# A change to a kernel

A Trainium2 kernel in raw Bass. Each change is traced through the code before it is run; then its result is given, and at the end why.

## The inputs

From the reference program:

~~~python
kernel_name = 'mk_flamingo_gated_d4_seqx_r8_97fbf6'
~~~

The reference program's inputs, by name, type and shape:

~~~text
x: float32 [2, 512, 128]
ctx_1024: float32 [2, 77, 128]
mask_1x1xSxS2_bk1: bool [1, 1, 512, 77]
mask_BxSx1_ik1: int32 [2, 512, 1]
g_xattn: float32 [4]
g_ffn: float32 [4]
L0_xattn_Wq: float32 [128, 128]
L0_xattn_Wk: float32 [128, 128]
L0_xattn_Wv: float32 [128, 128]
L0_xattn_Wp: float32 [128, 128]
L0_xattn_bp: float32 [128]
L0_xattn_lq1: float32 [4]
L0_xattn_lk1: float32 [4]
L0_xattn_lq2: float32 [4]
L0_xattn_lk2: float32 [4]
L0_xattn_subln_w: float32 [8]
L0_ffn_router_w: float32 [128, 8]
L0_ffn_w1: float32 [8, 128, 512]
L0_ffn_w2: float32 [8, 512, 128]
L1_xattn_Wq: float32 [128, 128]
L1_xattn_bq: float32 [128]
L1_xattn_Wk: float32 [128, 128]
L1_xattn_bk: float32 [128]
L1_xattn_Wv: float32 [128, 128]
L1_xattn_bv: float32 [128]
L1_xattn_Wo: float32 [128, 128]
L1_xattn_bo: float32 [128]
L1_ffn_W_r: float32 [128, 128]
L1_ffn_W_k: float32 [128, 128]
L1_ffn_W_v: float32 [128, 128]
L1_ffn_mu_r: float32 [128]
L1_ffn_mu_k: float32 [128]
L2_xattn_Wq: float32 [128, 128]
L2_xattn_bq: float32 [128]
L2_xattn_Wk: float32 [128, 128]
L2_xattn_bk: float32 [128]
L2_xattn_Wv: float32 [128, 128]
L2_xattn_bv: float32 [128]
L2_xattn_Wo: float32 [128, 128]
L2_xattn_bo: float32 [128]
L2_ffn_router_w: float32 [8, 128]
L2_ffn_router_bias: float32 [8]
L2_ffn_sw1: float32 [128, 256]
L2_ffn_sw3: float32 [128, 256]
L2_ffn_sw2: float32 [256, 128]
L2_ffn_ew1: float32 [8, 128, 128]
L2_ffn_ew2: float32 [8, 128, 128]
L3_xattn_Wq: float32 [128, 128]
L3_xattn_bq: float32 [128]
L3_xattn_Wk: float32 [128, 128]
L3_xattn_bk: float32 [128]
L3_xattn_Wv: float32 [128, 128]
L3_xattn_bv: float32 [128]
L3_xattn_Wo: float32 [128, 128]
L3_xattn_bo: float32 [128]
L3_ffn_mosa_router_w: float32 [128, 8]
L3_ffn_mosa_wqkv: float32 [128, 8, 192]
L3_ffn_mosa_wo: float32 [512, 128]
L3_ffn_dense_wqkv: float32 [128, 8, 192]
L3_ffn_dense_wo: float32 [512, 128]
~~~

## The kernel

This version passes the check below. Parts that the changes do not touch are left out, as marked.

~~~python
from contextlib import ExitStack
import numpy as np
import concourse.bass as bass
from concourse import mybir
F32 = mybir.dt.float32
I32 = mybir.dt.int32
U8 = mybir.dt.uint8
ALU = mybir.AluOpType
ACT = mybir.ActivationFunctionType
AX = mybir.AxisListType
D = 128
B = 2
T = 512
N = B * T
NT = N // 128
TB = T // 128
# ... lines 17 to 30 left out
NHD = 8
HP = 64
ROT = 32
SEL = T // 8
FIRST_SPARSE = 4
SPARSE = [(0, "columns"), (0, "ranks")]
for _b in range(B):
    SPARSE += [(_b, s) for s in ("gather", "angles", "turn0", "swapped", "qk", "v", "turn1", "scores", "turn2",
# ... lines 39 to 45 left out
def signals(c):
    units = B * c["nsub"]
    parts = units * len(c["chunks"])
    first = B if c["layer"] == 0 else 0
    return dict(q_zeroed=1, keys=1, k_placed=1, values=B, v_placed=B, query=B if c["layer"] == 0 else units, q_placed=units,
                k_built=units, scores=units * TB, max_taken=units * TB, max_rows=units, max_placed=units,
                shifted=parts, probs=parts, weighed=parts, p_masked=parts if c["layer"] == 2 else 0, o_taken=units,
                dens=B, recs=B, rec_bcast=B * c["nsub"] // 2, normed=first, att_raw=first, att_sq=first, rms_ms=first, rms_eps=first, rms_r=first,
                rms_wide=first, rms_bcast=first, att_done=B, projected=B, y_placed=B)
# ... lines 55 to 64 left out
CONST = columns(("ident", 128), ("center", 128), ("tri", 128), ("ones", 128), ("mean", 1),
# ... lines 66 to 68 left out
CONST3 = columns(("causal", 128), ("ropec", 512), ("ropes", 512), ("tab", 256), ("iota64", 64))
# ... lines 70 to 73 left out
def constants():
    c = np.zeros((128, CONST["_"]), np.float32)
    p = np.arange(128)
    def put(name, a):
        lo, hi = CONST[name]
        c[:a.shape[0], lo:hi] = a.reshape(a.shape[0], -1)
    put("ident", np.eye(128))
# ... lines 81 to 101 left out
    def put3(name, a):
        lo, hi = CONST3[name]
        d[:a.shape[0], lo:hi] = a.reshape(a.shape[0], -1)
# ... lines 105 to 107 left out
    ang = (np.arange(T, dtype=np.float32)[:, None] * inv).astype(np.float32)
# ... lines 109 to 111 left out
    put3("ropec", cos2.T)
    put3("ropes", sin2.T)
# ... lines 114 to 122 left out
def build(nc, A, out):
    with ExitStack() as ctx:
        sems = {}
        def S(name):
            if name not in sems:
                sems[name] = ctx.enter_context(nc.semaphore(name))
            return sems[name]
        def sb(name, shape, dt=F32):
            return ctx.enter_context(nc.sbuf_tensor(name, shape, dt))
        PS = ctx.enter_context(nc.psum_tensor("PS", [128, 8, 512], F32))
# ... lines 133 to 146 left out
        sw13 = sb("sw13", [128, 2, 256])
# ... lines 148 to 162 left out
        def C3(name, p0=0, p=128):
            lo, hi = CONST3[name]
            return cst3[p0:p, lo:hi]
# ... lines 166 to 171 left out
        ident = C("ident")
        sq = sb("sq", [128, B, T])
        xc = sb("xc", [128, B, T])
# ... lines 175 to 177 left out
        hp = sb("hp", [128, B, T + 1])
        h = [hp[:, b, 1:T + 1] for b in range(B)]
# ... lines 180 to 190 left out
        PTB = sb("PTB", [128, 8, T])
        QA = PTB[:].rearrange("p (b s) t -> p b s t", b=B)
        mx = sb("mx", [128, B, 4, TB, 8])
        PT = sb("PT", [128, 4, T])
        OT = sb("OT", [128, B, 2, T])
        G = OT[:].rearrange("p b z t -> p b (z t)")
        qf = OT[:, 0]
        den4 = sb("den4", [32, 4, T])
        den = den4[0:8]
        rec = sb("rec", [128, B, TB, 32])
        att = sb("att", [128, B, T])
        rms = sb("rms", [128, B, 64])
        rmsr = sb("rmsr", [128, B, TB, 16])
        yb = sb("yb", [128, B, T])
        keep = wmoe[:, E * F:E * F + 5 * T].rearrange("p (c t) -> p c t", c=5)
        mbias = sb("mbias", [128, TB, SK])
        sm = wmoe[:, 0:4 * 308].rearrange("p (n k) -> p n k", n=2)
        pool_iota = sb("pool_iota", [128, 1024])
# ... lines 209 to 217 left out
        kvm = sb("kvm", [128, B, 128])
        ksh = sb("ksh", [128, B, 16])
        combT = pool_iota
        rt = sb("rt", [128, 10, 64])
        QK = [wmoe[:, 0:4 * T].rearrange("p (j t) -> p j t", j=4),
              wmoe[:, 4 * T:8 * T].rearrange("p (j t) -> p j t", j=4), PTB[:, 4:8]]
        AVT = wmoe[:, 8 * T:16 * T].rearrange("p (b n t) -> p b n t", b=B, n=4)
        GT = [sq[:, 0, :], sq[:, 1, :], xc[:, 0, :], xc[:, 1, :]]
        xg = att[:, 0, :]
        sqk = OT[0:64, 0]
        spv = OT[0:64, 1]
        spp = att[0:64, 1, :]
        spo = yb[0:64, 0, :]
        sdiff = yb[0:64, 1, :]
        sps = sb("sps", [64, 4, 8])
# ... lines 233 to 239 stand in the diff
        block = ctx.enter_context(nc.Block())
        loads = [[("xT", x[:]), ("const", cst[:])],
                 [("wa0", wa0), ("ctx", ctxr[:]), ("cols", cols[:]), ("minus0", keys[32:40, :])],
                 [("rw0", rw0[:]), ("w1", wmoe[:, 0:E * F]), ("w2", wmoe[:, E * F:2 * E * F])],
                 [("rows", rows[:]), ("wa1", wa1), ("wf1", wf1[:])],
                 [("wa2", wa2), ("minus1", keys[64:72, 0:half_]), ("maskr", maskr[:]), ("maskq", maskq[:]),
                  ("mask3", mask3)],
                 [("sw13", sw13[:]), ("sw2", sw2[:]), ("ew1", wlate[:, 0:1024]), ("ew2", wlate[:, 1024:2048])],
                 [("wa3", wa3), ("minus2", keys[64:68, half_:half_ + 16 * SK])],
                 [("const3", cst3[:]), ("wd", wd[:]), ("wod", wod[:]), ("wom", wom[:])],
                 [("wm", wm[:])]]
        lot = {name: n for n, group in enumerate(loads) for name, _ in group}
        @block.sync
        def _(sp):
            for n, group in enumerate(loads):
# ... lines 255 to 258 left out
                for name, dst in group:
                    if name == "minus0":
                        sp.wait_ge(S("pool_set"), 1)
                    shape, src = dst.shape, A[name]
                    if len(shape) == 3:
                        src = src.rearrange("p (a b) -> p a b", a=shape[1])
                    elif len(shape) == 4:
                        src = src.rearrange("p (a b c) -> p a b c", a=shape[1], b=shape[2])
                    sp.dma_start(dst, src).then_inc(S(f"loaded_{n}"), 16)
            for b in range(B):
                sp.wait_ge(S("x_ready"), 2 * 8 + b + 1 - 2)
                sp.dma_start(out[:, b * T:(b + 1) * T], x[:, b * T:(b + 1) * T]).then_inc(S("stored"), 16)
# ... lines 271 to 281 left out
        xb = [x[:, b * T:(b + 1) * T] for b in range(B)]
        @block.tensor
        def _(pe):
            def mm(o, l, r, start=True, stop=True):
                return nc.tensor.matmul(o, l, r, start=start, stop=stop, skip_group_check=True)
            def layernorm(i):
# ... lines 288 to 301 left out
                for b in range(B):
                    k = 2 * i + b + 1
                    pe.wait_ge(S("ln_rstd"), k)
                    for t in range(TB):
                        last = nc.tensor.transpose(PS[:, 2 * b + 1, t * 128:(t + 1) * 128],
                                                   rstd[:, b, t:t + 1].to_broadcast([128, 128]), ident)
                    last.then_inc(S("ln_bcast"), 1)
            def attention(a, i, w, kbias):
# ... lines 310 to 355 left out
                def maxima(u):
# ... lines 357 to 362 left out
                    for t in range(TB):
                        last = nc.tensor.transpose(PS[0:nh, 7, t * 128:(t + 1) * 128], mx[:, b, s, t, 0:nh], ident)
# ... lines 365 to 398 left out
                def dens(b):
                    pe.wait_ge(s_("o_taken"), before(a, "o_taken") + nsub * (b + 1))
                    pe.wait_ge(s_("max_placed"), before(a, "max_placed") + min(nsub * (b + 1) + 1, len(units)))
                    for t in range(TB):
                        for s in range(nsub):
                            at = t * 32 + s * nh
                            last = nc.tensor.transpose(PS[:, 7, at:at + nh], den[0:nh, s, t * 128:(t + 1) * 128],
                                                       ident[0:nh, 0:nh])
                    last.then_inc(s_("dens"), 1)
                def spread(b, z):
                    if z == 0:
                        pe.wait_ge(s_("recs"), before(a, "recs") + b + 1)
                    else:
                        pe.wait_ge(s_("normed"), before(a, "normed") + b + 1)
                    if z == 0:
                        pe.wait_ge(s_("max_placed"), before(a, "max_placed") + placed(b))
                    for t in range(TB):
                        last = nc.tensor.transpose(PS[:, 7, t * 128:(t + 1) * 128],
                                                   xc[:, z, t * 128:(t + 1) * 128], ident)
                    last.then_inc(s_("rec_bcast"), 1)
# ... lines 419 to 425 left out
                def rms_spread(b):
                    pe.wait_ge(s_("rms_wide"), before(a, "rms_wide") + b + 1)
                    pe.wait_ge(s_("max_placed"), before(a, "max_placed") + placed(b))
                    for t in range(TB):
                        last = nc.tensor.transpose(PS[:, 7, t * 128:(t + 1) * 128],
                                                   xc[:, 0, t * 128:(t + 1) * 128], ident)
# ... lines 432 to 435 left out
                def ending(b):
                    yield lambda: dens(b)
                    yield lambda: spread(b, 0)
                    if a == 0:
                        yield lambda: spread(b, 1)
# ... lines 441 to 459 left out
            def moe():
                layernorm(1)
                arrived(pe, "rw0")
                for b in range(B):
                    pe.wait_ge(S("ln_h"), 2 + b + 1)
                    for t in range(TB):
                        n = b * TB + t
                        nc.tensor.transpose(PS[:, 4 + b, t * 128:(t + 1) * 128], h[b][:, t * 128:(t + 1) * 128], ident)
# ... lines 468 to 479 left out
                for t in range(NT):
                    last = nc.tensor.transpose(PS[:, 4 + t // 4, (t % 4) * 128:(t % 4) * 128 + 128],
                                               r8t[:, 5, t:t + 1].to_broadcast([128, 128]), ident)
                last.then_inc(S("moe_slots"), 1)
                for t in range(NT):
                    last = nc.tensor.transpose(PS[:, 6 + t // 4, (t % 4) * 128:(t % 4) * 128 + 128],
                                               r8t[:, 6, t:t + 1].to_broadcast([128, 128]), ident)
# ... lines 487 to 520 left out
            def linear():
# ... lines 522 to 543 left out
                for b in range(B):
                    pe.wait_ge(S("lin_rec"), b + 1)
                    for t in range(TB):
                        last = nc.tensor.transpose(PS[:, 2 * b + 1, t * 128:(t + 1) * 128],
                                                   xc[:, b, t * 128:(t + 1) * 128], ident)
# ... lines 549 to 563 left out
            def experts():
# ... lines 565 to 572 left out
                arrived(pe, "sw13", "sw2", "ew1", "ew2")
                def ups(n):
                    j, b = divmod(n, 2)
# ... lines 576 to 578 left out
                    if j < 2:
                        mm(PS[:, 2 + n % 2, :], sw13[:, 0, j * 128:(j + 1) * 128], h[b]).then_inc(S("ex_up"), 1)
                        mm(PS[:, 4 + n % 2, :], sw13[:, 1, j * 128:(j + 1) * 128], h[b]).then_inc(S("ex_up"), 1)
                    else:
                        e = j - 2
                        mm(PS[:, 2 + n % 2, :], ew1[:, e, :], h[b]).then_inc(S("ex_up"), 1)
                        mm(PS[:, 4 + n % 2, :], ident[:, e:e + 1].to_broadcast([128, 128]),
                           combT[:, b * T:(b + 1) * T]).then_inc(S("ex_up"), 1)
                def downs(n):
                    j, b = divmod(n, 2)
# ... lines 589 to 592 left out
                for n in range(1, 21):
                    if n == 4:
                        pe.wait_ge(S("ex_comb"), 1)
                        for t in range(NT):
                            last = nc.tensor.transpose(PS[0:8, 6 + t // 4, (t % 4) * 128:(t % 4) * 128 + 128],
                                                       rt[:, 9, t * 8:t * 8 + 8], ident)
# ... lines 599 to 603 left out
            def final_layer():
                layernorm(7)
                arrived(pe, "const3", "wd")
                def prepare(r):
                    b, p = divmod(r, 4)
                    for j in range(3):
                        last = mm(PS[:, j, :], wd[:, p * 384 + j * 128:p * 384 + (j + 1) * 128], h[b])
                    last.then_inc(S("d_pair"), 1)
                def router(b):
                    mm(PS[0:8, 4 + b, :], rw0[:, 16:24], h[b]).then_inc(S("sp_router"), 1)
                    for t in range(TB):
                        last = nc.tensor.transpose(PS[:, 6 + b, t * 128:(t + 1) * 128], h[b][:, t * 128:(t + 1) * 128],
                                                   ident)
                    last.then_inc(S("sp_tokens"), 1)
                def values(n):
                    b, t = divmod(n, TB)
# ... lines 620 to 633 stand in the diff
                def maxima(u):
                    pe.wait_ge(S("d_max"), u + 1)
                    for t in range(TB):
                        last = nc.tensor.transpose(PS[0:1, 3, t * 128:(t + 1) * 128], mxd[:, u % 2, t:t + 1], ident)
                    last.then_inc(S("d_max_row"), 1)
                def shifted(u, k):
                    r, z = divmod(u, 2)
                    g = 4 * u + k
                    if k == 0:
                        pe.wait_ge(S("d_max_placed"), u + 1)
                    if g >= 2:
                        pe.wait_ge(S("d_probs"), g - 1)
                    mm(PS[:, 4 + g % 2, k * 128:512], QK[r % 3][:, 2 + z, k * 128:(k + 1) * 128],
                       QK[r % 3][:, z, k * 128:512]).then_inc(S("d_shifted"), 1)
                def weigh(u, k):
                    b, hd = divmod(u, NHD)
                    g = 4 * u + k
# ... lines 651 to 659 stand in the diff
                    if (b, s) == (1, "gather"):
                        pe.wait_ge(S("x_ready"), 2 * 7 + 1)
                    elif s != "columns":
                        pe.wait_ge(S("sp_taken"), made(b, s) - 1 if s != "y" else made(b, "out1"))
                    heads = [slice(hd * 64, hd * 64 + 64) for hd in range(8)]
                    if s == "columns":
                        pe.wait_ge(S("sp_selected"), 1)
                        for t in range(TB):
                            last = nc.tensor.transpose(PS[:, 7, t * 40:t * 40 + 40], wk[:, t * 128:(t + 1) * 128],
                                                       ident[0:40, 0:40])
                    elif s == "ranks":
                        mm(PS[:, 7, 0:64], C("tri"), selT[:, 0, :], stop=False)
                        last = mm(PS[:, 7, 0:64], C("ones"), selT[:, 1, :], start=False)
                    elif s == "gather":
                        pe.wait_ge(S("sp_G"), TB * (b + 1))
                        for t in range(TB):
                            last = mm(PS[:, 7, :], htok[:, b * TB + t, :], PT[:, t, :], start=(t == 0), stop=(t == TB - 1))
                    elif s == "angles":
                        for t in range(TB):
                            last = mm(PS[0:64, 7, :], C3("tab")[:, t * 64:(t + 1) * 64], PT[:, t, :], start=(t == 0),
                                      stop=(t == TB - 1))
                    elif s[:4] == "turn":
                        q = int(s[4:])
                        for t in range(TB):
                            last = nc.tensor.transpose(PS[:, 7, t * 128:(t + 1) * 128], PT[:, t, q * 128:(q + 1) * 128],
                                                       ident)
                    elif s == "swapped":
                        for hd, hs in enumerate(heads):
                            mm(PS[64:128, 7, hd:hd + 1], xg[:, hs], rw0[:, 16 + hd:17 + hd])
                        for hd, hs in enumerate(heads):
                            last = mm(PS[0:64, 7, hs], wm[:, hd * 256 + 128:hd * 256 + 192], xg[:, hs])
                    elif s == "qk":
                        pe.wait_ge(S("sp_gate"), b + 1)
                        for hd, hs in enumerate(heads):
                            last = mm(PS[:, 7, hs], wm[:, hd * 256:hd * 256 + 128], xg[:, hs])
                    elif s == "v":
                        for hd, hs in enumerate(heads):
                            last = mm(PS[0:64, 7, hs], xg[:, hs], wm[:, hd * 256 + 192:hd * 256 + 256])
                    elif s == "scores":
                        pe.wait_ge(S("sp_roped"), b + 1)
                        for hs in heads:
                            last = mm(PS[0:64, 7, hs], sqk[:, 0, hs], sqk[:, 1, hs])
                    elif s == "weights":
                        pe.wait_ge(S("sp_p"), b + 1)
                        for hs in heads:
                            last = nc.tensor.transpose(PS[0:64, 7, hs], spp[:, hs], ident[0:64, 0:64])
                    elif s == "sums":
                        for hs in heads:
                            last = mm(PS[0:64, 7, hs], spv[:, 0, hs], spv[:, 1, hs])
                    elif s in ("out0", "out1"):
                        for j in range(4):
# ... lines 711 to 717 stand in the diff
                            last = mm(PS[:, 7, :], spz[:, q, :], GT[q], start=False, stop=(q == 3))
                    last.then_inc(S("last_y" if s == "y" else "sp_product"), 1)
                NU = B * NHD
                pe.wait_ge(S("ln_h"), 2 * 7 + 1)
                pe.wait_ge(S("ln_act"), 4 * 8)
                prepare(0)
                router(0)
                for n in range(TB):
                    if n == 0:
                        pe.wait_ge(S("sp_htok"), 1)
                    if n >= 2:
                        pe.wait_ge(S("d_v_placed"), n - 1)
                    values(n)
                pe.wait_ge(S("ln_h"), 2 * 7 + 2)
                pe.wait_ge(S("d_v_placed"), TB)
                router(1)
                pe.wait_ge(S("d_raw"), 4)
                pe.wait_ge(S("d_swap"), 4)
# ... lines 736 to 745 left out
                for u in range(NU):
                    r, z = divmod(u, 2)
                    shifted(u, 0)
                    shifted(u, 1)
                    if u + 1 < NU:
                        scores(u + 1)
                    if u == 0:
                        pe.wait_ge(S("d_v_placed"), NT)
                        pe.wait_ge(S("pool_set"), POOL_SET["last"])
                    weigh(u, 0)
                    if u == FIRST_SPARSE:
                        arrived(pe, "wm", "wod", "wom")
                    sparse(*slot(u, 0))
                    weigh(u, 1)
                    shifted(u, 2)
# ... lines 761 to 772 stand in the diff
            linear()
            rwkv()
            attention(1, 4, wa2, "bv2")
            experts()
            attention(2, 6, wa3, "bv3")
            final_layer()
        @block.scalar
        def _(act):
            A_ = nc.scalar.activation
            def layernorm(i):
                for b in range(B):
                    act.wait_ge(S("ln_centered"), 2 * i + b + 1)
                    A_(sq[:, b, :], PS[:, 2 * b, :], ACT.Square).then_inc(S("ln_act"), 1)
                    nc.scalar.copy(xc[:, b, :], PS[:, 2 * b, :]).then_inc(S("ln_act"), 1)
            def attention(a, i, kbias, obias, kfunc, qbias):
                c = ATTN[a]
# ... lines 789 to 791 left out
                for s in range(nsub):
# ... lines 793 to 796 left out
                    else:
                        last = nc.scalar.copy(dst, src)
# ... lines 799 to 801 left out
                for b in range(B):
                    for s in range(nsub):
                        if a == 0:
                            act.wait_ge(s_("query"), before(a, "query") + b + 1)
                            nc.scalar.copy(QA[0:qd, b, s, :],
# ... lines 807 to 813 left out
                def place(u):
                    b, s = units[u]
                    act.wait_ge(s_("max_rows"), before(a, "max_rows") + u + 1)
                    nc.scalar.copy(QA[mr:mr + nh, b, s, :], PS[0:nh, 7, :]).then_inc(s_("max_placed"), 1)
# ... lines 818 to 850 left out
            def moe():
                layernorm(1)
                for b in range(B):
                    act.wait_ge(S("moe_logits"), b + 1)
                    nc.scalar.copy(htok[:, b * TB:(b + 1) * TB, :],
# ... lines 856 to 859 left out
                for k in range(2):
                    nc.scalar.copy(destb[:, k * 512:(k + 1) * 512], PS[:, 4 + k, :]).then_inc(S("moe_bcopied"), 1)
                act.wait_ge(S("moe_slots"), 2)
                for k in range(2):
                    nc.scalar.copy(gateb[:, k * 512:(k + 1) * 512], PS[:, 6 + k, :]).then_inc(S("moe_bcopied"), 1)
# ... lines 865 to 869 left out
            def linear():
                layernorm(2)
                for b in range(B):
                    act.wait_ge(S("lin_num"), b + 1)
                    nc.scalar.copy(yb[:, b, :], PS[:, 2 * b, :]).then_inc(S("lin_numc"), 1)
# ... lines 875 to 885 left out
            def experts():
# ... lines 887 to 889 left out
                for n in range(20):
                    if n == 4:
                        act.wait_ge(S("ex_combT"), 1)
                        for k in range(2):
                            last = nc.scalar.copy(combT[0:8, k * 512:(k + 1) * 512], PS[0:8, 6 + k, :])
# ... lines 895 to 900 left out
            def final_layer():
                layernorm(7)
                def pair(r, j):
# ... lines 904 to 906 left out
                    for z in range(2):
                        nc.scalar.copy(QK[r % 3][0:64, 2 * j + z, :],
                                       PS[64 * z:64 * z + 64, j, :]).then_inc(S("d_raw"), 1)
                def router(b):
                    act.wait_ge(S("sp_router"), b + 1)
                    nc.scalar.copy(wk[32 * b:32 * b + 8, :], PS[0:8, 4 + b, :]).then_inc(S("sp_work"), 1)
                    act.wait_ge(S("sp_tokens"), b + 1)
                    nc.scalar.copy(htok[:, b * TB:(b + 1) * TB, :],
                                   PS[:, 6 + b, :].rearrange("p (t f) -> p t f", t=TB)).then_inc(S("sp_htok"), 1)
                def values(n):
                    act.wait_ge(S("d_values"), n + 1)
                    nc.scalar.copy(VD[n].rearrange("p (q c d) -> p q c d", q=4, c=3)[:, :, 0:3:2, :],
                                   PS[:, 6 + n % 2, :].rearrange("p (q c d) -> p q c d", q=4, c=2)
                                   ).then_inc(S("d_v_placed"), 1)
                def max_row(u):
                    r, z = divmod(u, 2)
                    act.wait_ge(S("d_max_row"), u + 1)
                    nc.scalar.copy(QK[r % 3][64:65, z, :], PS[0:1, 3, :]).then_inc(S("d_max_placed"), 1)
                def sparse(b, s):
                    if s in ("gather", "v", "weights", "sums") or s and s[:4] == "turn":
# ... lines 927 to 929 left out
                        nc.scalar.copy(out, PS[0:p, 7, :]).then_inc(S("sp_taken"), 1)
                    elif s == "qk":
                        act.wait_ge(S("sp_product"), made(b, s))
                        nc.scalar.copy(sqk[:, 0, :], PS[0:64, 7, :])
                        nc.scalar.copy(sqk[:, 1, :], PS[64:128, 7, :]).then_inc(S("sp_taken"), 1)
                    elif s == "swapped":
# ... lines 936 to 940 left out
                NU = B * NHD
# ... lines 942 to 954 left out
                for u in range(NU):
                    r, z = divmod(u, 2)
                    for k in range(4):
                        g = 4 * u + k
                        act.wait_ge(S("d_shifted"), g + 1)
                        if g >= 4:
                            act.wait_ge(S("d_weighed"), g - 3)
                        A_(PTB[:, g % 4, k * 128:512], PS[:, 4 + g % 2, k * 128:512], ACT.Exp,
                           scale=HP ** -0.5).then_inc(S("d_probs"), 1)
                        if k == 1:
                            sparse(*slot(u, 0))
                    if u == 0:
                        act.wait_ge(S("pool_set"), POOL_SET["last"])
                    if u + 1 < NU:
                        max_row(u + 1)
                    sparse(*slot(u, 1))
# ... lines 971 to 976 stand in the diff
            act.wait_ge(S("lam_dots"), 2)
            A_(small[:, 2:4], small[:, 0:2], ACT.Exp).then_inc(S("gates"), 1)
            attention(0, 0, None, "bp", None, None)
            moe()
            linear()
            rwkv()
            attention(1, 4, "bk2", "bo2", ACT.Identity, "bq2")
            experts()
            attention(2, 6, "bk3", "bo3", ACT.Tanh, "bq3")
            final_layer()
        @block.vector
        def _(dve):
            link = Chain(dve, "dve_own")
            v = nc.vector
            def layernorm(i):
                for b in range(B):
# ... lines 993 to 999 left out
            def widen(dst, src, width):
                n = src.shape[2]
                return v.tensor_copy(dst.rearrange("p (t n w) -> p t n w", t=TB, n=n),
                                     src.unsqueeze(3).to_broadcast([128, TB, n, width]))
# ... lines 1004 to 1006 left out
            def attention(a, i, layer):
# ... lines 1008 to 1027 left out
                def maxima(u):
                    b, s = units[u]
                    for t in range(TB):
# ... lines 1031 to 1034 left out
                        if a == 1:
                            dst = sm[:, n % 2, :].rearrange("p (j h k) -> p j h k", j=2, k=SK)
                            for j in range(2):
                                ins = v.tensor_tensor(dst[:, j], src[:, j],
                                                      mbias[:, t, :].unsqueeze(1).to_broadcast([128, 4, SK]), ALU.add)
# ... lines 1040 to 1058 left out
                def reciprocals(b):
                    dve.wait_ge(s_("dens"), before(a, "dens") + b + 1)
                    link(v.reciprocal(rec[:, b, :, 0:nsub * nh],
                                      PS[:, 7, 0:128].rearrange("p (t n) -> p t n", t=TB)[:, :, 0:nsub * nh]))
                    for z in range(nsub // 2):
                        ins = widen(xc[:, z, :], rec[:, b, :, 2 * z * nh:2 * (z + 1) * nh], 64 // nh)
# ... lines 1065 to 1077 left out
                def root(b):
# ... lines 1079 to 1081 left out
                    widen(xc[:, 0, :], rmsr[:, b, :, :], 8).then_inc(s_("rms_wide"), 1)
# ... lines 1083 to 1086 left out
                def add(b):
                    dve.wait_ge(s_("y_placed"), before(a, "y_placed") + b + 1)
                    if a == 2:
                        link(v.tensor_tensor(yb[:, b, :], yb[:, b, :], mask3f[:, b * T:(b + 1) * T], ALU.mult))
# ... lines 1091 to 1107 left out
            def first_max(vals, out_, tmp, m):
                v3 = lambda t: t.rearrange("p (t e) -> p t e", e=8)
                link(v.tensor_reduce(m, v3(vals), AX.X, ALU.max))
                link(v.tensor_tensor(v3(tmp), v3(vals), m.unsqueeze(2).to_broadcast([128, 8, 8]), ALU.is_equal))
                link(v.tensor_tensor(tmp, tmp, C("firstw"), ALU.mult))
                link(v.tensor_reduce(m, v3(tmp), AX.X, ALU.max))
                link(v.tensor_tensor(v3(out_), v3(tmp), m.unsqueeze(2).to_broadcast([128, 8, 8]), ALU.is_equal))
            v3 = lambda t: t.rearrange("p (t e) -> p t e", e=8)
            def moe():
# ... lines 1117 to 1120 left out
                v.tensor_tensor(v3(rt[:, 1, :]), v3(rt[:, 0, :]), r8t[:, 0, :].unsqueeze(2).to_broadcast([128, 8, 8]),
# ... lines 1122 to 1132 left out
                link(v.reciprocal(r8t[:, 6, :], r8t[:, 7, :]))
# ... lines 1134 to 1142 left out
                for t in range(NT):
                    if t >= 2:
                        dve.wait_ge(S("moe_gathered"), t - 1)
                    v.tensor_scalar(G[:, t % 2, :], pool_iota[:], r8t[:, 5, t:t + 1], None,
# ... lines 1147 to 1159 left out
                for b in range(B):
                    link(v.tensor_tensor(yb[:, b, :], gateb[:, b * T:(b + 1) * T], PS[:, 2 + b, :], ALU.mult))
                    residual(b, 4)
            def linear():
# ... lines 1164 to 1170 left out
                v.tensor_tensor(kvm[:], PS[:, 5, 0:256].rearrange("p (b f) -> p b f", b=B),
                                C("block8").unsqueeze(1).to_broadcast([128, B, 128]), ALU.mult)
                v.tensor_tensor(ksh[:], PS[:, 5, 256:288].rearrange("p (b f) -> p b f", b=B),
                                C("head8").unsqueeze(1).to_broadcast([128, B, 16]), ALU.mult).then_inc(S("lin_kvm"), 1)
# ... lines 1175 to 1178 left out
                for b in range(B):
                    dve.wait_ge(S("lin_num"), b + 1)
                    link(v.tensor_scalar(rms[:, b, :], PS[:, 4 + b, 0:64], 1e-8, None, ALU.add))
                    link(v.reciprocal(rmsr[:, b, :, :], rms[:, b, :].rearrange("p (t n) -> p t n", t=TB)))
                    widen(xc[:, b, :], rmsr[:, b, :, :], 8).then_inc(S("lin_rec"), 1)
# ... lines 1184 to 1190 left out
            def rwkv():
                layernorm(3)
                for b in range(B):
                    dve.wait_ge(S("ln_h"), 2 * 3 + b + 1)
                    for mu, dst in ((0, xc), (1, sq)):
                        link(v.tensor_scalar(dst[:, b, :], hp[:, b, 0:T], small[:, 6 + mu:7 + mu], None, ALU.mult))
# ... lines 1197 to 1205 left out
            def experts():
                layernorm(5)
                dve.wait_ge(S("ex_sig"), 1)
                def routing():
# ... lines 1210 to 1217 left out
                    link(v.reciprocal(r8t[:, 3, :], r8t[:, 2, :]))
# ... lines 1219 to 1221 left out
                    link(v.tensor_tensor(v3(rt[:, 4, :]), v3(rt[:, 4, :]),
                                         r8t[:, 3, :].unsqueeze(2).to_broadcast([128, 8, 8]), ALU.mult))
                    link(v.tensor_tensor(v3(rt[:, 2, :]), v3(rt[:, 2, :]),
                                         r8t[:, 4, :].unsqueeze(2).to_broadcast([128, 8, 8]), ALU.mult))
# ... lines 1226 to 1238 left out
            def final_layer():
                v.memset(wk, 0.0).then_inc(S("sp_cleared"), 1)
                layernorm(7)
                def swap(r):
                    dve.wait_ge(S("d_pair"), r + 1)
                    if r >= 1:
                        dve.wait_ge(S("d_roped"), 2 * r)
                    for j in range(4):
                        v.tensor_tensor(den4[:, j, :], PS[32 * j:32 * j + 32, 2, :], C3("ropes", 0, 32),
                                        ALU.mult).then_inc(S("d_swap"), 1)
                def maxima(u):
                    dve.wait_ge(S("d_scores"), u + 1)
                    link(v.tensor_tensor(PS[:, 0:4, 384:512], PS[:, 0:4, 384:512],
                                         C3("causal").unsqueeze(1).to_broadcast([128, 4, 128]), ALU.add))
                    for t in range(TB):
                        ins = v.tensor_reduce(mxd[:, u % 2, t:t + 1], PS[:, t, (3 - t) * 128:512], AX.X, ALU.max)
                    ins.then_inc(S("d_max"), 1)
                def diagonal(u, k):
                    g = 4 * u + k
                    dve.wait_ge(S("d_probs"), g + 1)
                    blk = PTB[:, g % 4, k * 128:(k + 1) * 128]
# ... lines 1260 to 1271 stand in the diff
                    link(v.max(m8[:], wk))
                    link(v.match_replace(wk, m8[:], wk, -BIG))
                def one_hots(b):
                    for t in range(TB):
                        at = t * 16 + b * 8
                        v.tensor_tensor(PT[:, t, :].rearrange("p (h s) -> p h s", h=8),
                                        C3("iota64").unsqueeze(1).to_broadcast([128, 8, 64]),
                                        selT[:, 2, at:at + 8].unsqueeze(2).to_broadcast([128, 8, 64]),
                                        ALU.is_equal).then_inc(S("sp_G"), 1)
                h64 = lambda t: t.rearrange("p (h s) -> p h s", h=8)
                def sparse(b, s):
                    def product():
                        dve.wait_ge(S("sp_product"), made(b, s))
                    if s == "columns":
                        product()
# ... lines 1287 to 1306 left out
                    elif s == "swapped":
# ... lines 1308 to 1311 left out
                    elif s == "qk":
                        dve.wait_ge(S("sp_taken"), made(b, s))
                        link(v.tensor_tensor(sqk[0:32, :, :], sqk[0:32, :, :],
                                             trig[:, 0, :].unsqueeze(1).to_broadcast([32, 2, T]), ALU.mult))
                        v.tensor_tensor(sqk[0:32, :, :], sqk[0:32, :, :], trig[:, 2:4, :],
                                        ALU.add).then_inc(S("sp_roped"), 1)
                    elif s == "scores":
                        product()
                        v.tensor_tensor(h64(sdiff), h64(PS[0:64, 7, :]),
                                        C3("causal", 0, 64)[:, 0:64].unsqueeze(1).to_broadcast([64, 8, 64]),
# ... lines 1322 to 1324 left out
                        v.tensor_tensor(h64(sdiff), h64(sdiff), sps[:, 1, :].unsqueeze(2).to_broadcast([64, 8, 64]),
                                        ALU.subtract).then_inc(S("sp_diff"), 1)
                    elif s == "weights":
# ... lines 1328 to 1331 left out
                        link(v.reciprocal(sps[:, 3, :], sps[:, 3, :]))
                    elif s == "turn3" and b == 0:
                        product()
                        one_hots(1)
                    elif s in ("out0", "out1"):
                        a = int(s[-1])
                        product()
                        for z in range(2):
                            ins = v.tensor_tensor(
                                spz[64 * z:64 * z + 64, 2 * a:2 * a + 2, :],
                                PS[0:64, 7, :].rearrange("p (c z d) -> p c z d", c=2, z=2)[:, :, z, :],
                                sps[:, 3, 4 * a:4 * a + 4].rearrange("p (c z) -> p c z", c=2)[:, :, z].unsqueeze(2)
                                .to_broadcast([64, 2, 128]), ALU.mult)
                        ins.then_inc(S("sp_taken"), 1)
                    elif s == "y":
                        dve.wait_ge(S("last_y"), b + 1)
                        v.scalar_tensor_tensor(xb[b], PS[:, 7, :], tg[:, 7:8], xb[b], ALU.mult,
# ... lines 1349 to 1354 stand in the diff
                    r, z = divmod(u, 2)
                    diagonal(u, 0)
                    diagonal(u, 1)
                    if u + 1 < NU:
                        maxima(u + 1)
                    sparse(*slot(u, 0))
                    diagonal(u, 2)
                    diagonal(u, 3)
# ... lines 1363 to 1375 stand in the diff
            v.tensor_reduce(small[:, 0:1], small[:, 8:12], AX.X, ALU.add).then_inc(S("lam_dots"), 1)
            dve.wait_ge(S("lam_dots"), 1)
            link(v.tensor_tensor(small[:, 8:12], V("lq2"), V("lk2"), ALU.mult))
            v.tensor_reduce(small[:, 1:2], small[:, 8:12], AX.X, ALU.add).then_inc(S("lam_dots"), 1)
            dve.wait_ge(S("gates"), 2)
            link(v.tensor_tensor(small[:, 4:5], small[:, 3:4], small[:, 2:3], ALU.subtract))
            link(v.tensor_scalar(small[:, 4:5], small[:, 4:5], -LAMBDA_INIT, None, ALU.add))
            link(v.tensor_scalar(small[:, 5:6], V("subln"), 1.0 - LAMBDA_INIT, None, ALU.mult))
            link(v.tensor_scalar(small[:, 6:7], V("mur"), -1.0, 1.0, ALU.mult, ALU.add))
            link(v.tensor_scalar(small[:, 7:8], V("muk"), -1.0, 1.0, ALU.mult, ALU.add))
            dve.wait_ge(S("gates"), 2)
            attention(0, 0, 0)
            moe()
            linear()
            rwkv()
            dve.wait_ge(S("pool_set"), POOL_SET["keep"])
# ... lines 1392 to 1397 left out
        def _(pool):
# ... lines 1399 to 1403 left out
            def attention(a, i):
# ... lines 1405 to 1408 left out
                if a == 1:
                    arrived(pool, "minus1")
                g.memset(QA if a == 0 else QA[mr:128, :, 0:nsub], 0.0).then_inc(s_("q_zeroed"), 1)
                pool.wait_ge(s_("q_zeroed"), before(a, "q_zeroed") + 1)
                km = C({0: "kmask4", 1: "kmask8", 2: "kmask16"}[a], qd)
                for b in range(B):
                    for s in range(nsub):
                        g.tensor_tensor(KA[a][0:qd, b, s, :].rearrange("p (n k) -> p n k", k=SK),
                                        kT[0:qd, s, b * SK:(b + 1) * SK].unsqueeze(1).to_broadcast([qd, nh, SK]),
                                        km.unsqueeze(2).to_broadcast([qd, nh, SK]), ALU.mult).then_inc(s_("k_built"), 1)
                layernorm(i)
                if a == 0:
                    for b in range(B):
                        pool.wait_ge(s_("rms_eps"), before(a, "rms_eps") + b + 1)
                        g.tensor_tensor(rmsr[:, b, :, :], rms[:, b, :].rearrange("p (t n) -> p t n", t=TB),
                                        mhalf[:].rearrange("p (t n) -> p t n", t=TB), ALU.pow).then_inc(s_("rms_r"), 1)
# ... lines 1425 to 1437 stand in the diff
                pool.wait_ge(S("d_roped"), 2)
                pool.wait_ge(S("pool_set"), POOL_SET["slots"] + 2)
                for ones in (keys[:, 0:6 * 768], mask3f[:, 0:768], ctxf[:, 0:768]):
                    g.memset(ones.rearrange("p (n d) -> p n d", d=192)[:, :, 64:128], 1.0).then_inc(S("pool_set"), 1)
                pool.wait_ge(S("pool_set"), POOL_SET["last"])
                for r in range(1, B * NHD // 2):
                    rope(r)
            g.memset(keys[:, :], 0.0).then_inc(S("pool_set"), 1)
            g.memset(mhalf[:], -0.5).then_inc(S("pool_set"), 1)
            g.memset(hp[:, :, 0:1], 0.0).then_inc(S("pool_set"), 1)
            pool.wait_ge(S("pool_set"), 3)
            arrived(pool, "const")
            for a, one, nh in ((0, "vone8", 8), (2, "vone16", 4)):
                for b in range(B):
                    for z in range(2):
                        last = g.tensor_copy(VA[a][:, b, z, :, 64:64 + nh], C(one).rearrange("p (c n) -> p c n", n=nh))
                        last.then_inc(S("pool_set"), 1)
            attention(0, 0)
            g.iota(pool_iota[:], [[1, 1024]], base=0, channel_multiplier=0,
# ... lines 1457 to 1468 left out
            for q in range(2):
                g.memset(QK[q][64:128, 0:2, :], 0.0).then_inc(S("pool_set"), 1)
                g.memset(QK[q][64:128, 2:4, :], -1.0).then_inc(S("pool_set"), 1)
            attention(2, 6)
            final_layer()
def layout(i):
    f = np.float32
    A = {}
    A["xT"] = i["x"].reshape(N, D).T
# ... lines 1478 to 1481 left out
    for l, o in ((0, "Wp"), (1, "Wo"), (2, "Wo"), (3, "Wo")):
        A[f"wa{l}"] = pack(*(i[f"L{l}_xattn_{n}"].T for n in ("Wq", "Wk", "Wv", o)))
    A["wf1"] = pack(*(i[f"L1_ffn_{n}"].T for n in ("W_r", "W_k", "W_v")))
    A["rw0"] = pack(i["L0_ffn_router_w"], i["L2_ffn_router_w"].T, i["L3_ffn_mosa_router_w"])
    A["w1"] = i["L0_ffn_w1"].transpose(1, 0, 2).reshape(D, -1)
    A["w2"] = i["L0_ffn_w2"].reshape(E, 4, 128, D).transpose(2, 0, 1, 3).reshape(128, -1)
    A["sw13"] = pack(i["L2_ffn_sw1"], i["L2_ffn_sw3"])
# ... lines 1489 to 1491 left out
    swapped = np.r_[ROT // 2:ROT, 0:ROT // 2]
# ... lines 1493 to 1495 left out
    for p in range(0, NHD, 2):
        parts += [q[:, p], q[:, p + 1], k[:, p], k[:, p + 1], q[:, p][:, swapped], q[:, p + 1][:, swapped],
                  k[:, p][:, swapped], k[:, p + 1][:, swapped]]
# ... lines 1499 to 1501 left out
    A["wm"] = pack(*(t for n in range(8) for t in (q[:, n], k[:, n], q[:, n][:, swapped], k[:, n][:, swapped], v[:, n])))
# ... lines 1503 to 1505 left out
    def put(name, a):
        lo, hi = COLS[name]
        cols[:a.shape[0], lo:hi] = a
# ... lines 1509 to 1515 left out
    for l in (2, 3):
        put(f"bq{l}", i[f"L{l}_xattn_bq"].reshape(2, 64).T)
        put(f"bk{l}", i[f"L{l}_xattn_bk"].reshape(2, 64).T)
# ... lines 1519 to 1521 left out
    m = i["mask_1x1xSxS2_bk1"].reshape(T, SK)
    A["maskr"] = m.T[np.arange(5 * 128) % SK].reshape(5, 128, T).transpose(1, 0, 2).reshape(128, -1)
# ... lines 1524 to 1527 left out
def kernel(**inputs):
# ... lines 1529 to 1532 left out
    A = {k: nc.dram_tensor(k + "_dram", a.shape, mybir.dt.from_np(a.dtype), kind="ExternalInput").ap()
# ... lines 1534 to 1538 left out
    return np.ascontiguousarray(y.T).reshape(B, T, D)
~~~

## The check

Each version is built for the chip and then run in the instruction-level simulator with its race detector on. The run must end, and the outputs must be finite and agree with the reference within bounds. A version can fail by a data race, a semaphore race, a deadlock, NaN or inf, wrong values, a read of memory that it has not written, or a refusal by the build. The simulator fills memory that was never written with NaN and refuses most reads of bytes that still belong to an earlier tile.

## Change 1, to the kernel above

~~~diff
--- before.py
+++ after.py
@@ -233,7 +233,9 @@
         trig = wa[0:32].rearrange("p n a d -> p n (a d)")
         spz = rt[:, 0:8, :].rearrange("p (q a) c -> p q (a c)", q=4)
         mxd = sb("mxd", [128, 2, TB])
-        recd = pool_iota[:, 0:T]
+        recd = sb("recd", [128, TB, 2])
+        dend = pool_iota[:].rearrange("p (r t) -> p r t", r=2)
+        wide = sw13[:].rearrange("p a t -> p (a t)")
         wk = yb[0:40, 0, :]
         m8 = sb("m8", [40, 8])
         selT = sb("selT", [128, 3, 64])
@@ -620,14 +622,17 @@
                     mm(PS[:, 6 + n % 2, :], h[b][:, t * 128:(t + 1) * 128], wd[:, 1536:2048]).then_inc(S("d_values"), 1)
                 def scores(u):
                     r, z = divmod(u, 2)
-                    if z == 0:
+                    if u == 0:
+                        pe.wait_ge(S("d_first"), 2)
+                    else:
                         pe.wait_ge(S("d_roped"), 2 * (r + 1))
-                    if u > 0:
                         pe.wait_ge(S("d_max"), u)
                     for t in reversed(range(TB)):
                         if t == TB - 2:
                             pe.wait_ge(S("d_swap"), 4 * min(r + 2, NU // 2))
                             pe.wait_ge(S("d_raw"), 4 * min(r + 2, NU // 2))
+                            if z == 0 and r >= 2:
+                                pe.wait_ge(S("d_normed"), r - 1)
                         last = mm(PS[:, t, (3 - t) * 128:512], QK[r % 3][0:64, z, t * 128:(t + 1) * 128],
                                   QK[r % 3][0:64, 2 + z, 0:(t + 1) * 128])
                     last.then_inc(S("d_scores"), 1)
@@ -651,9 +656,21 @@
                     pe.wait_ge(S("d_masked"), g + 1)
                     if k == 0 and u > 0:
                         pe.wait_ge(S("d_taken"), u)
+                        pe.wait_ge(S("d_den"), u)
                     at = hd // 2 * 192 + hd % 2 * 64
                     mm(PS[:, 6, k * 128:512], VD[b * TB + k][:, at:at + 128], PTB[:, g % 4, k * 128:512],
                        start=(k == 0), stop=(k == 3)).then_inc(S("d_weighed"), 1)
+                def dens(p):
+                    if p == NU // 2 - 1:
+                        pe.wait_ge(S("d_den"), NU)
+                    for t in range(TB):
+                        last = mm(PS[:, 0, 2 * t:2 * t + 2], dend[:, p % 2, t * 128:(t + 1) * 128], ident[:, 0:128:64])
+                    last.then_inc(S("d_dens"), 1)
+                def spread(p):
+                    pe.wait_ge(S("d_wide"), p + 1)
+                    for t in range(TB):
+                        last = nc.tensor.transpose(PS[:, 1, t * 128:(t + 1) * 128], wide[:, t * 128:(t + 1) * 128], ident)
+                    last.then_inc(S("d_spread"), 1)
                 def sparse(b, s):
                     if s is None:
                         return
@@ -711,7 +728,7 @@
                             hd = 4 * int(s[-1]) + j
                             last = mm(PS[0:64, 7, j * 128:(j + 1) * 128], spo[:, heads[hd]], wom[:, hd, :])
                     elif s == "y":
-                        pe.wait_ge(S("d_taken"), NHD * (b + 1))
+                        pe.wait_ge(S("d_normed"), NHD // 2 * (b + 1))
                         for q in range(4):
                             mm(PS[:, 7, :], wod[:, q, :], AVT[:, b, q, :], start=(q == 0), stop=False)
                         for q in range(4):
@@ -761,12 +778,19 @@
                     shifted(u, 3)
                     if u + 1 < NU:
                         maxima(u + 1)
+                    if z == 1 and r > 0:
+                        dens(r - 1)
                     sparse(*slot(u, 1))
                     if z == 0 and r + 2 < NU // 2:
                         prepare(r + 2)
                     weigh(u, 2)
                     weigh(u, 3)
+                    if z == 1 and r > 0:
+                        spread(r - 1)
                     sparse(*slot(u, 2))
+                pe.wait_ge(S("d_normed"), NU // 2 - 1)
+                dens(NU // 2 - 1)
+                spread(NU // 2 - 1)
                 sparse(1, "y")
             attention(0, 0, wa0, None)
             moe()
@@ -971,6 +995,11 @@
                     if z == 0 and r + 2 < NU // 2:
                         pair(r + 2, 0)
                         pair(r + 2, 1)
+                    act.wait_ge(S("d_weighed"), 4 * (u + 1))
+                    if z == 0 and r >= 2:
+                        act.wait_ge(S("d_dens"), r - 1)
+                    nc.scalar.copy(dend[64 * z:64 * z + 64, r % 2, :],
+                                   PS[64 - 64 * z:128 - 64 * z, 6, :]).then_inc(S("d_den"), 1)
                     sparse(*slot(u, 2))
             arrived(act, "cols")
             A_(tg[:], V("g"), ACT.Tanh).then_inc(S("gates"), 1)
@@ -1260,12 +1289,17 @@
                     v.scalar_tensor_tensor(blk, blk, BIG, C("tri"), ALU.min, ALU.mult).then_inc(S("d_masked"), 1)
                 def take(u):
                     b, hd = divmod(u, NHD)
-                    z = hd % 2
-                    mine, other = slice(64 * z, 64 * z + 64), slice(64 - 64 * z, 128 - 64 * z)
+                    mine = slice(64 * (hd % 2), 64 * (hd % 2) + 64)
                     dve.wait_ge(S("d_weighed"), 4 * (u + 1))
-                    link(v.reciprocal(recd[mine, :], PS[other, 6, :]))
-                    v.tensor_tensor(AVT[mine, b, hd // 2, :], PS[mine, 6, :], recd[mine, :],
-                                    ALU.mult).then_inc(S("d_taken"), 1)
+                    v.tensor_copy(AVT[mine, b, hd // 2, :], PS[mine, 6, :]).then_inc(S("d_taken"), 1)
+                def recip(p):
+                    dve.wait_ge(S("d_dens"), p + 1)
+                    link(v.reciprocal(recd[:], PS[:, 0, 0:2 * TB].rearrange("p (t n) -> p t n", n=2)))
+                    widen(wide, recd[:], 64).then_inc(S("d_wide"), 1)
+                def norm(p):
+                    b, q = divmod(p, 4)
+                    dve.wait_ge(S("d_spread"), p + 1)
+                    v.tensor_tensor(AVT[:, b, q, :], AVT[:, b, q, :], PS[:, 1, :], ALU.mult).then_inc(S("d_normed"), 1)
                 def top(n):
                     if n == 0:
                         dve.wait_ge(S("sp_work"), 2)
@@ -1349,6 +1383,15 @@
                                                ALU.add).then_inc(S("x_ready"), 1)
                 NU = B * NHD
                 swap(0)
+                dve.wait_ge(S("d_swap"), 4)
+                dve.wait_ge(S("d_raw"), 4)
+                first = QK[0][0:32, 0:4:2, :]
+                v.tensor_tensor(first, first, C3("ropec", 0, 32).unsqueeze(1).to_broadcast([32, 2, T]),
+                                ALU.mult).then_inc(S("d_first"), 1)
+                dve.wait_ge(S("d_first"), 1)
+                v.tensor_tensor(first, first, den4[:, 0:4:2, :], ALU.add).then_inc(S("d_first"), 1)
+                for n in range(4):
+                    top(n)
                 swap(1)
                 maxima(0)
                 for u in range(NU):
@@ -1363,13 +1406,18 @@
                     sparse(*slot(u, 1))
                     if z == 0 and r + 2 < NU // 2:
                         swap(r + 2)
-                    if u < SEL // 16:
-                        top(2 * u)
-                        top(2 * u + 1)
-                    if u == SEL // 16 - 1:
+                    if z == 1 and r > 0:
+                        recip(r - 1)
+                    if 4 + u < SEL // 8:
+                        top(4 + u)
+                    if 4 + u == SEL // 8 - 1:
                         v.tensor_scalar(wk, wk, -BIG, None, ALU.is_equal).then_inc(S("sp_selected"), 1)
                     take(u)
+                    if z == 1 and r > 0:
+                        norm(r - 1)
                     sparse(*slot(u, 2))
+                recip(NU // 2 - 1)
+                norm(NU // 2 - 1)
                 sparse(1, "y")
             arrived(dve, "cols", "const")
             link(v.tensor_tensor(small[:, 8:12], V("lq1"), V("lk1"), ALU.mult))
@@ -1425,13 +1473,15 @@
             def final_layer():
                 layernorm(7)
                 def rope(r):
-                    qk = QK[r % 3][0:32]
+                    qk, swapped = QK[r % 3][0:32], den4[:]
+                    if r == 0:
+                        qk, swapped = qk[:, 1:4:2, :], den4[:, 1:4:2, :]
                     pool.wait_ge(S("d_raw"), 4 * (r + 1))
-                    g.tensor_tensor(qk, qk, C3("ropec", 0, 32).unsqueeze(1).to_broadcast([32, 4, T]),
+                    g.tensor_tensor(qk, qk, C3("ropec", 0, 32).unsqueeze(1).to_broadcast([32, qk.shape[1], T]),
                                     ALU.mult).then_inc(S("d_roped"), 1)
                     pool.wait_ge(S("d_roped"), 2 * r + 1)
                     pool.wait_ge(S("d_swap"), 4 * (r + 1))
-                    g.tensor_tensor(qk, qk, den4[:], ALU.add).then_inc(S("d_roped"), 1)
+                    g.tensor_tensor(qk, qk, swapped, ALU.add).then_inc(S("d_roped"), 1)
                 rope(0)
                 g.memset(QK[2][64:128, 0:2, :], 0.0).then_inc(S("pool_set"), 1)
                 g.memset(QK[2][64:128, 2:4, :], -1.0).then_inc(S("pool_set"), 1)
~~~

### Trace

1. The diff, hunk by hunk.
- Buffers: `recd` becomes its own [128,4,2] tensor. `dend` is `pool_iota` as [128,2,512]. `wide` is `sw13` as [128,512].
- PE `scores`: unit 0 waits on `d_first`, other units on `d_roped` and `d_max`. A new wait on `d_normed` stands inside the t loop.
- PE `weigh`: adds a wait on `d_den`. New `dens` writes bank 0 columns 0:8. New `spread` writes bank 1.
- PE sparse `y`: waits on `d_normed` in place of `d_taken`.
- PE loop: `dens(r - 1)` and `spread(r - 1)` at odd u, and a tail for pair 7.
- ACT loop: copies the other half of bank 6 into `dend` and increments `d_den`.
- DVE: `take` becomes a copy; `recip` and `norm` are new.
- DVE prologue: ropes planes 0 and 2 of QK[0], and runs four `top` calls early.
- DVE loop: one `top` per u, plus `recip` and `norm` at odd u and in a tail.
- Pool `rope(0)`: covers planes 1 and 3 only.

2. Space. `recd` adds 4*2*4 = 32 bytes per partition; `dend` and `wide` are views. The growth is small, so no sum is formed.

3. Do the views clash with old users? `sw13` is read by PE in `ups`, and `pool_iota` as `combT` is also read there. The first `wide` write follows `dve.wait_ge(S("d_dens"), p + 1)`, and the first `dend` write follows `act.wait_ge(S("d_weighed"), 4 * (u + 1))`. Both increments come from PE matmuls later than the expert ones, and the Trainium skill's TensorE page says MATMULs complete in program order. Both are ordered.

4. Is the arithmetic of the pair right? For z=0, `at` selects values then ones, so the denominator is in PS[64:128,6] and goes to `dend[0:64]`. For z=1 PS[0:64,6] goes to `dend[64:128]`. `ident[:, 0:128:64]` has two columns and picks rows 0 and 64, so bank 0 receives [token, 2] per t, 8 columns in all. `widen(wide, recd[:], 64)` fills 4*2*64 = 512 columns. The transpose puts head n's reciprocal on partitions 64n to 64n+63, which are AVT's rows for that head.

5. Does the new parallel read of bank 6 collide? At z=0 DVE reads partitions 0:64 and ACT reads 64:128; at z=1 they change places. These are different quadrants, and the Trainium skill's PSUM page gives the collision per bank and quadrant. The next writer, `weigh(u,0)`, waits for both `d_taken` and `d_den` at u.

6. First rope. DVE waits `d_swap` 4 and `d_raw` 4, multiplies planes 0 and 2, waits `d_first` 1, then adds `den4` planes 0 and 2. Pool does planes 1 and 3 under `d_roped`. `scores(0)` uses planes 0 and 2 and waits `d_first` 2; `scores(1)` uses planes 1 and 3 and waits `d_roped` 2. `swap(1)` also waits `d_roped` 2 and follows DVE's own add. The read sets and waits agree.

7. The `top` count: n = 0..3 before the loop, then 4..7 at u = 0..3, eight in all for SEL = 64. `sp_selected` fires at u=3, ahead of FIRST_SPARSE = 4. `top(0)` waits `sp_work` 2, which ACT's two `router` copies give. ACT's order in lines 942 to 954 is left out.

8. `dend` reuse. At u=4 (r=2, z=0) ACT waits `d_dens` 1, from `dens(0)` issued by PE at u=3. `dens(0)` needs copies 0 and 1; `weigh(3,0)` ahead of it waited `d_den` 3. The last one waits `d_den` 16. Taken alone, these waits can be met.

9. Can the new wait in `scores` be met where it stands? The lines are `if z == 0 and r >= 2:` and `pe.wait_ge(S("d_normed"), r - 1)`, with r and z taken from the unit passed in. The call is `scores(u + 1)` inside iteration u.
- u=0: scores(1), z=1, no wait.
- u=1: scores(2), r=1, no wait. No spread, since r=0.
- u=2: scores(3), z=1, no wait.
- u=3: scores(4), r=2, z=0. At t=3 the matmul goes out; at t=2 PE waits `d_normed` >= 1.

10. Who raises `d_normed` to 1? Only `norm(0)`, through `v.tensor_tensor(... PS[:, 1, :], ALU.mult).then_inc(S("d_normed"), 1)`. DVE calls `norm(r - 1)` under `if z == 1 and r > 0`, first at u=3, after `take(3)`. That call needs at least two things from PE:
- `take(3)` waits `d_weighed` 16, that is `weigh(3,3)`.
- `norm(0)` waits `d_spread` 1, that is `spread(0)`.

On PE both stand in iteration 3 after `scores(4)`: the order is shifted(3,0), shifted(3,1), scores(4), weigh(3,0), ..., dens(0), ..., weigh(3,3), spread(0). PE is an in-order stream, so it cannot reach them while it waits.

11. Could an earlier spread or norm supply the count? At u=1 both guards give r=0 and skip. At u=2 z is 0. The two tail calls come after the loop. The omitted PE lines 736 to 745 stand before the loop; even an extra `spread` there would still need a DVE `norm`, and DVE's code from `NU = B * NHD` to its loop, printed in full, calls none. So `d_normed` is 0 when PE asks for 1.

12. What do the others do? ACT stops at the exp of group 14, which needs `shifted(3,2)`. DVE stops in `maxima(4)`, which needs `d_scores` 5 from the stuck `scores(4)`. Nobody raises `d_normed`. The cycle does not depend on timing.

13. Remaining places. `dens(0)` into bank 0 comes after PE's `maxima(4)`, which has waited `d_max` 5, so DVE has left that bank. The `recip` and `norm` reads of banks 0 and 1 against the scores after them matter only from u=4 on, which is never reached. Bank 1 is next rewritten after `spread(0)` by `scores(5)`, an odd unit, where the z == 0 guard puts no wait; that is a possible race, but behind the stop. The `y` wait of 4 at b=0 is also behind it.

14. Weighing. Operands and shapes appear legal, and the accesses up to u=3 are ordered by the printed waits. The certain fault on every schedule is PE waiting at `scores(4)` for a norm that depends on its own later `weigh(3,3)` and `spread(0)`. The possible bank 1 race lies later. The forecast is a deadlock in the final layer at u=3.

Verdict before the run: it deadlocks (chance of passing: 3 in 100).

### Result

The version deadlocked.

~~~text
DeadlockException: Deadlock detected!
simulate(): machine quiescent with 30 timeline(s) still parked — deadlock:
  core 0 I-1646: parked on SemWait { wait: SyncWait { sync_type: semaphore, id: 205, ant_name: Some("d_normed"), wait_mode: sem_ge_imm, wait_value: Some(1), wait_reg: None }, receive_overhead_ns: 29 }
  core 0 I-2943: parked on SemWait { wait: SyncWait { sync_type: semaphore, id: 198, ant_name: Some("d_shifted"), wait_mode: sem_ge_imm, wait_value: Some(15), wait_reg: None }, receive_overhead_ns: 4 }
  core 0 I-4120: parked on SemWait { wait: SyncWait { sync_type: semaphore, id: 194, ant_name: Some("d_scores"), wait_mode: sem_ge_imm, wait_value: Some(5), wait_reg: None }, receive_overhead_ns: 7 }
[cut]
~~~

## Trying a fix

Steps 9 to 12 found it: the d_normed wait of 1 is PE's in scores(4), d_scores 5 DVE's, d_shifted 15 ACT's; the rest is cut. Guard z == 1 protects bank 1. The left-out slot table might put sparse y before spread(3) at u=9, so spread and norm move ahead.

~~~diff
--- before.py
+++ after.py
@@ -632,5 +632,5 @@
                             pe.wait_ge(S("d_swap"), 4 * min(r + 2, NU // 2))
                             pe.wait_ge(S("d_raw"), 4 * min(r + 2, NU // 2))
-                            if z == 0 and r >= 2:
+                            if z == 1 and r >= 2:
                                 pe.wait_ge(S("d_normed"), r - 1)
                         last = mm(PS[:, t, (3 - t) * 128:512], QK[r % 3][0:64, z, t * 128:(t + 1) * 128],
@@ -781,4 +781,5 @@
                     if z == 1 and r > 0:
                         dens(r - 1)
+                        spread(r - 1)
                     sparse(*slot(u, 1))
                     if z == 0 and r + 2 < NU // 2:
@@ -786,6 +787,4 @@
                     weigh(u, 2)
                     weigh(u, 3)
-                    if z == 1 and r > 0:
-                        spread(r - 1)
                     sparse(*slot(u, 2))
                 pe.wait_ge(S("d_normed"), NU // 2 - 1)
@@ -1404,9 +1403,10 @@
                     diagonal(u, 2)
                     diagonal(u, 3)
+                    if z == 1 and r > 0:
+                        recip(r - 1)
+                        norm(r - 1)
                     sparse(*slot(u, 1))
                     if z == 0 and r + 2 < NU // 2:
                         swap(r + 2)
-                    if z == 1 and r > 0:
-                        recip(r - 1)
                     if 4 + u < SEL // 8:
                         top(4 + u)
@@ -1414,6 +1414,4 @@
                         v.tensor_scalar(wk, wk, -BIG, None, ALU.is_equal).then_inc(S("sp_selected"), 1)
                     take(u)
-                    if z == 1 and r > 0:
-                        norm(r - 1)
                     sparse(*slot(u, 2))
                 recip(NU // 2 - 1)
~~~

The first wait for norm(0) now stands in scores(5), one iteration after PE issues spread(0), and it still guards banks 0 and 1 before scores and prepare rewrite them. The earlier spread needs only recip, which needs only dens, so no cycle forms, and y finds four norms. Risk: the left-out slot table. A pass is more likely than not. Chance of passing: 77 in 100.

The patched version passed the check.

The run confirms that the build and check accept this order; it was not run on a chip. The guard cures the fault. The hunks moving `spread` and `norm` add order: PE waits for DVE's reciprocals before `weigh(u, 2)`. They rest on a guess at the left-out slot table and were not tested alone. "needs only recip, which needs only dens" is false: `recip` also stands behind `maxima(u + 1)` and `diagonal(u, 3)` on DVE.

## Why change 1 failed

The deciding rule comes from the code: a wait on one stream must not need a later instruction of that stream. Before the change no such wait stood here: `scores` waited for ropes, maxima, swaps and copies, whose PE sources all stood earlier. The Trainium skill's hang guide names unsatisfiable semaphore waits as a cause of hangs, so a chip would hang too (not run).

The trace in hindsight. The forecast of the trace was right, and steps 9 to 11 decided it. Step 11 met left-out PE lines, but closed on DVE's printed prologue, which calls no `norm`.

Step 13's second fault, scores(5) rewriting bank 1 with no wait on `norm(0)`, is in the failing code but never reached. Its other waits, `d_roped` 6, `d_max` 5, `d_swap` 16 and `d_raw` 16, do not cover the norm. The patched version does not have it, since z == 1 puts the wait there. The deadlock itself shows nothing about that race (not run).

To carry over. When a change adds a wait inside a software-pipelined call such as `scores(u + 1)`, evaluate its guard with the argument of the call, then check that every instruction of the waiting engine that the count needs, also through what stands earlier on the other engines, comes before that wait. Also check that the guard falls on the unit that really overwrites the protected banks.
